# A change to a kernel

A Trainium2 kernel in Tile for eight cores. Each change is traced through the code before it is run; then its result is given, and at the end why.

## The inputs

From the reference program:

~~~python
kernel_name = 'mk_xattn_ffn_d1_seqx_r4_f7fc60'
~~~

The reference program's inputs, by name, type and shape, before any split over the cores:

~~~text
x: bfloat16 [4, 1024, 256]
ctx_768: bfloat16 [4, 154, 192]
L0_xattn_Wq: bfloat16 [256, 1024]
L0_xattn_Wk: bfloat16 [192, 1024]
L0_xattn_Wv: bfloat16 [192, 1024]
L0_xattn_Wo: bfloat16 [1024, 256]
L0_xattn_bo: bfloat16 [256]
L0_ffn_w_gate: bfloat16 [704, 256]
L0_ffn_w_up: bfloat16 [704, 256]
L0_ffn_w_down: bfloat16 [256, 704]
~~~

## The kernel

This version passes the check below.

~~~python
from concourse import mybir
import concourse.bass as bass
from concourse.masks import make_identity
F32 = mybir.dt.float32
BF = mybir.dt.bfloat16
U16 = mybir.dt.uint16
U32 = mybir.dt.uint32
ALU = mybir.AluOpType
ACT = mybir.ActivationFunctionType
AX = mybir.AxisListType
GROUP = [list(range(8))]
def input_shard_spec():
    eight = ("core_a", "core_b", "hbm")
    return {
        "x": (("core_a", "core_b"), "hbm", None),
        "ctx_768": (("core_a", "core_b"), None, None),
        "L0_ffn_w_gate": (eight, None),
        "L0_ffn_w_up": (eight, None),
        "L0_ffn_w_down": (eight, None),
    }
def kernel(tc, ins, outs):
    nc = tc.nc
    out = outs[0]
    x, ctx = ins["x"], ins["ctx_768"]
    Wq, Wk, Wv = ins["L0_xattn_Wq"], ins["L0_xattn_Wk"], ins["L0_xattn_Wv"]
    Wo, bo = ins["L0_xattn_Wo"], ins["L0_xattn_bo"]
    wg, wu, wd = ins["L0_ffn_w_gate"], ins["L0_ffn_w_up"], ins["L0_ffn_w_down"]
    T, MR = 4, 26
    EPS = 1e-5
    def bcast(ap, n):
        return ap.unsqueeze(len(ap.shape)).broadcast_to(list(ap.shape) + [n])
    with tc.sbuf_pool(name="const", bufs=1) as cp, tc.sbuf_pool(name="work", bufs=2) as wp, \
            tc.tile_pool(name="pd", bufs=2, space=bass.MemoryType.PSUM) as pd, \
            tc.tile_pool(name="pm", bufs=4, space=bass.MemoryType.PSUM) as pm, \
            nc.allow_low_precision("bf16 working precision"):
        x_sb = cp.tile([128, T, 256], BF, name="x_sb")
        nc.sync.dma_start(out=x_sb[:], in_=x[0].rearrange("(t p) c -> p t c", p=128))
        ctx_a = cp.tile([128, 192], BF, name="ctx_a")
        ctx_b = cp.tile([MR, 192], BF, name="ctx_b")
        nc.scalar.dma_start(out=ctx_a[:], in_=ctx[0, 0:128, :])
        nc.scalar.dma_start(out=ctx_b[:], in_=ctx[0, 128:154, :])
        wt = cp.tile([128, 704], BF, name="wt")
        nc.vector.memset(wt[:], 0.0)
        nc.gpsimd.dma_start(out=wt[0:88, 0:256], in_=wg[:, :])
        nc.gpsimd.dma_start(out=wt[0:88, 256:512], in_=wu[:, :])
        nc.gpsimd.dma_start(out=wt[96:128, :], in_=wd[:, :])
        wk_sb = cp.tile([96, 2, 1024], BF, name="wk_sb")
        nc.scalar.dma_start(out=wk_sb[:], in_=Wk.rearrange("(k p) d -> p k d", p=96))
        wq_sb = cp.tile([128, 2, 1024], BF, name="wq_sb")
        nc.sync.dma_start(out=wq_sb[:], in_=Wq.rearrange("(k p) d -> p k d", p=128))
        wv_sb = cp.tile([96, 2, 1024], BF, name="wv_sb")
        nc.sync.dma_start(out=wv_sb[:], in_=Wv.rearrange("(k p) d -> p k d", p=96))
        wo_sb = cp.tile([128, 8, 256], BF, name="wo_sb")
        nc.sync.dma_start(out=wo_sb[:], in_=Wo.rearrange("(k p) d -> p k d", p=128))
        bo_sb = cp.tile([128, 256], BF, name="bo_sb")
        nc.gpsimd.dma_start(out=bo_sb[:], in_=bo[:].unsqueeze(0).broadcast_to([128, 256]))
        ident = cp.tile([128, 128], BF, name="ident")
        make_identity(nc, ident[:])
        mhalf = cp.tile([128, 1], F32, name="mhalf")
        nc.vector.memset(mhalf[:], -0.5)
        wb = wt[:].rearrange("p (b j) -> p b j", j=16)
        w_amax = cp.tile([128, 44], F32, name="w_amax")
        nc.vector.tensor_reduce(out=w_amax[:], in_=wb, axis=AX.X, op=ALU.max, apply_absolute_value=True)
        w_s = cp.tile([128, 44], F32, name="w_s")
        nc.vector.tensor_scalar(w_s[:], w_amax[:], 1.0 / 6.0, 1e-12, op0=ALU.mult, op1=ALU.max)
        w_r = cp.tile([128, 44], F32, name="w_r")
        nc.vector.reciprocal(w_r[:], w_s[:])
        w_n = cp.tile([128, 704], F32, name="w_n")
        w_m = cp.tile([128, 704], F32, name="w_m")
        nb = w_n[:].rearrange("p (b j) -> p b j", j=16)
        nc.vector.scalar_tensor_tensor(out=nb, in0=wb, scalar=1.0 - 2.0 ** -22, in1=bcast(w_r[:], 16),
                                       op0=ALU.mult, op1=ALU.mult)
        nc.vector.tensor_scalar(w_m[:].bitcast(U32), w_n[:].bitcast(U32), 0x7F800000, None, op0=ALU.bitwise_and)
        nc.vector.tensor_scalar(w_m[:], w_m[:], 1.0, 1.5 * 2.0 ** 22, op0=ALU.max, op1=ALU.mult)
        nc.vector.tensor_tensor(w_n[:], w_n[:], w_m[:], op=ALU.add)
        nc.vector.tensor_tensor(w_n[:], w_n[:], w_m[:], op=ALU.subtract)
        w_q = cp.tile([128, 704], BF, name="w_q")
        nc.vector.tensor_tensor(
            w_q[0:88, 0:512].rearrange("p (w j b) -> p w b j", w=2, j=16),
            w_n[0:88, 0:512].rearrange("p (w b j) -> p w b j", w=2, j=16),
            bcast(w_s[0:88, 0:32].rearrange("p (w b) -> p w b", w=2), 16), op=ALU.mult)
        nc.vector.tensor_tensor(
            w_q[96:128, :].rearrange("p (j b) -> p b j", j=16),
            w_n[96:128, :].rearrange("p (b j) -> p b j", j=16),
            bcast(w_s[96:128, :], 16), op=ALU.mult)
        w_mine = cp.tile([128, 544], BF, name="w_mine")
        w_all = cp.tile([128, 8, 544], BF, name="w_all")
        tp = pm.tile([128, 544], BF, name="mm")
        for i in range(4):
            nc.tensor.transpose(tp[:, i * 88:(i + 1) * 88], w_q[0:88, i * 128:(i + 1) * 128], ident[0:88, 0:88])
        for i in range(6):
            w = 128 if i < 5 else 64
            nc.tensor.transpose(tp[0:w, 352 + i * 32:352 + (i + 1) * 32], w_q[96:128, i * 128:i * 128 + w],
                                ident[96:128, 96:128])
        nc.gpsimd.memset(w_mine[:], 0.0)
        nc.vector.tensor_copy(w_mine[:, 0:512], tp[:, 0:512])
        nc.vector.tensor_copy(w_mine[0:64, 512:544], tp[0:64, 512:544])
        def layernorm(dst, src, mv):
            st = wp.tile([128, 6], F32, name="bnst")
            nc.vector.bn_stats(st[:], src)
            nc.vector.bn_aggr(mv, st[:])
        def rstd_of(mv, n, name):
            ve = wp.tile([128, n], F32, name=name + "_ve")
            nc.vector.tensor_scalar(ve[:], mv[:, :, 1], EPS, None, op0=ALU.add)
            rs = wp.tile([128, n], F32, name=name + "_rs")
            nc.gpsimd.tensor_tensor(rs[:], ve[:], mhalf[:].broadcast_to([128, n]), op=ALU.pow)
            return rs
        mv1 = cp.tile([128, T, 2], F32, name="mv1")
        for t in range(T):
            layernorm(None, x_sb[:, t, :], mv1[:, t, :])
        rs1 = rstd_of(mv1, T, "ln1")
        xnT = cp.tile([128, 2, 512], BF, name="xnT")
        for t in range(T):
            xn = wp.tile([128, 256], BF, name="xn")
            nc.vector.tensor_scalar(xn[:], x_sb[:, t, :], mv1[:, t, 0:1], rs1[:, t:t + 1],
                                    op0=ALU.subtract, op1=ALU.mult)
            tp = pm.tile([128, 2, 128], BF, name="mm")
            for k in range(2):
                nc.tensor.transpose(tp[:, k, :], xn[:, k * 128:(k + 1) * 128], ident[:])
            nc.vector.tensor_copy(xnT[:, :, t * 128:(t + 1) * 128], tp[:])
        xb = cp.tile([128, T, 256], F32, name="xb")
        nc.gpsimd.tensor_tensor(xb[:], x_sb[:], bo_sb[:].unsqueeze(1).broadcast_to([128, T, 256]), op=ALU.add)
        ctxT = cp.tile([96, 2, 154], BF, name="ctxT")
        ctxR = cp.tile([96, 2, 4, 32], BF, name="ctxR")
        nc.gpsimd.memset(ctxR[:], 0.0)
        tp = pm.tile([128, 2, 256], BF, name="mm")
        for k in range(2):
            nc.tensor.transpose(tp[0:96, k, 0:128], ctx_a[:, k * 96:(k + 1) * 96], ident[:])
            nc.tensor.transpose(tp[0:96, k, 128:154], ctx_b[:, k * 96:(k + 1) * 96], ident[0:MR, 0:MR])
        nc.scalar.copy(ctxT[:], tp[0:96, :, 0:154])
        for k in range(2):
            nc.vector.tensor_copy(ctxR[:, k, :, 0:MR], ctxT[:, k, 128:154].unsqueeze(1).broadcast_to([96, 4, MR]))
        kT = cp.tile([128, 8, 128], BF, name="kT")
        kR = cp.tile([128, 8, 64], BF, name="kR")
        nc.gpsimd.memset(kR[:], 0.0)
        for c0 in range(0, 8, 2):
            pk = pm.tile([128, 2, 256], F32, name="mm")
            for c in (c0, c0 + 1):
                for k in range(2):
                    nc.tensor.matmul(pk[:, c - c0, 0:154], lhsT=wk_sb[:, k, c * 128:(c + 1) * 128], rhs=ctxT[:, k, :],
                                     start=(k == 0), stop=(k == 1))
            nc.scalar.copy(kT[:, c0:c0 + 2, :], pk[:, :, 0:128])
            nc.vector.tensor_copy(kR[0:64, c0:c0 + 2, 0:MR], pk[0:64, :, 128:154])
            nc.vector.tensor_copy(kR[64:128, c0:c0 + 2, 32:32 + MR], pk[64:128, :, 128:154])
        vM = cp.tile([128, 16, 65], BF, name="vM")
        vR = cp.tile([128, 4, 4, 65], BF, name="vR")
        nc.gpsimd.memset(vR[:], 0.0)
        nc.gpsimd.memset(vM[:, :, 64:65], 1.0)
        for j in range(4):
            nc.gpsimd.memset(vR[32 * j:32 * j + MR, :, j, 64:65], 1.0)
        for hf in range(2):
            pv = pm.tile([128, 512], F32, name="mm")
            for k in range(2):
                nc.tensor.matmul(pv[:], lhsT=ctxT[:, k, 0:128], rhs=wv_sb[:, k, hf * 512:(hf + 1) * 512],
                                 start=(k == 0), stop=(k == 1))
            nc.scalar.copy(vM[:, hf * 8:(hf + 1) * 8, 0:64], pv[:].rearrange("p (h d) -> p h d", d=64))
            pv = pm.tile([128, 512], F32, name="mm")
            for k in range(2):
                nc.tensor.matmul(pv[:], lhsT=ctxR[:, k].rearrange("p a b -> p (a b)"),
                                 rhs=wv_sb[:, k, hf * 512:(hf + 1) * 512], start=(k == 0), stop=(k == 1))
            pv4 = pv[:].rearrange("p (g j d) -> p g j d", g=2, j=4)
            for j in range(4):
                nc.vector.tensor_copy(vR[32 * j:32 * (j + 1), hf * 2:hf * 2 + 2, j, 0:64], pv4[32 * j:32 * (j + 1), :, j, :])
        attn = cp.tile([128, T, 1024], BF, name="attn")
        qT = cp.tile([128, 8, 512], BF, name="qT")
        etM = cp.tile([128, 16, 512], BF, name="etM")
        etR = cp.tile([128, 4, 512], BF, name="etR")
        for g2 in range(2):
            for c in range(g2 * 4, g2 * 4 + 4):
                pq = pm.tile([128, 512], F32, name="mm")
                for k in range(2):
                    nc.tensor.matmul(pq[:], lhsT=wq_sb[:, k, c * 128:(c + 1) * 128], rhs=xnT[:, k, :],
                                     start=(k == 0), stop=(k == 1))
                nc.vector.tensor_copy(qT[:, c, :], pq[:])
            pr = pd.tile([128, 2, 512], F32, name="dd")
            for gi in range(2):
                for i in range(2):
                    c = g2 * 4 + gi * 2 + i
                    nc.tensor.matmul(pr[64 * i:64 * (i + 1), gi, :], lhsT=kR[:, c, :], rhs=qT[:, c, :], start=True, stop=True)
            nc.scalar.activation(etR[:, g2 * 2:g2 * 2 + 2, :], pr[:], ACT.Exp, scale=0.125)
            for c in range(g2 * 4, g2 * 4 + 4):
                pdd = pd.tile([128, 2, 512], F32, name="dd")
                for i in range(2):
                    nc.tensor.matmul(pdd[:, i, :], lhsT=kT[64 * i:64 * (i + 1), c, :], rhs=qT[64 * i:64 * (i + 1), c, :],
                                     start=True, stop=True)
                nc.scalar.activation(etM[:, 2 * c:2 * c + 2, :], pdd[:], ACT.Exp, scale=0.125)
            for g in range(g2 * 2, g2 * 2 + 2):
                for t in range(T):
                    ts = slice(t * 128, (t + 1) * 128)
                    pa = pm.tile([128, 4, 65], F32, name="mm")
                    nc.tensor.matmul(pa[:].rearrange("p j d -> p (j d)"), lhsT=etR[:, g, ts],
                                     rhs=vR[:, g].rearrange("p j d -> p (j d)"), start=True, stop=False, skip_group_check=True)
                    for j in range(4):
                        h = 4 * g + j
                        nc.tensor.matmul(pa[:, j, :], lhsT=etM[:, h, ts], rhs=vM[:, h, :], start=False, stop=(j == 3),
                                         skip_group_check=True)
                    rr = wp.tile([128, 4], F32, name="rr")
                    nc.vector.reciprocal(rr[:], pa[:, :, 64])
                    nc.vector.tensor_tensor(attn[:, t, g * 256:(g + 1) * 256].rearrange("p (j d) -> p j d", j=4),
                                            pa[:, :, 0:64], bcast(rr[:], 64), op=ALU.mult)
        def quant(dst, src, B, nm):
            amax = wp.tile([128, B], F32, name=nm + "am")
            nc.vector.tensor_reduce(out=amax[:], in_=src.rearrange("p (j b) -> p b j", j=16), axis=AX.X, op=ALU.max,
                                    apply_absolute_value=True)
            s = wp.tile([128, B], F32, name=nm + "s")
            nc.vector.tensor_scalar(s[:], amax[:], 1.0 / 6.0, 1e-12, op0=ALU.mult, op1=ALU.max)
            sb = wp.tile([128, B], BF, name=nm + "sb")
            nc.gpsimd.tensor_copy(sb[:], s[:])
            r = wp.tile([128, B], BF, name=nm + "r")
            nc.vector.reciprocal(r[:], s[:])
            v = lambda ap: ap.rearrange("p (j b) -> p j b", j=16)
            bj = lambda ap: ap.unsqueeze(1).broadcast_to([128, 16, B])
            n = wp.tile([128, 16 * B], BF, name=nm + "n")
            nc.vector.tensor_tensor(v(n[:]), v(src), bj(r[:]), op=ALU.mult)
            m = wp.tile([128, 16 * B], BF, name=nm + "m")
            nc.vector.tensor_scalar(m[:].bitcast(U16), n[:].bitcast(U16), 0x7F80, None, op0=ALU.bitwise_and)
            nc.vector.tensor_scalar(m[:], m[:], 1.0, 96.0, op0=ALU.max, op1=ALU.mult)
            nc.vector.tensor_tensor(n[:], n[:], m[:], op=ALU.add)
            nc.vector.tensor_tensor(n[:], n[:], m[:], op=ALU.subtract)
            nc.vector.tensor_tensor(v(dst), v(n[:]), bj(sb[:]), op=ALU.mult)
        with tc.collective(replica_groups=GROUP, shared_outs=[w_all[:]], sems=1) as cc:
            cc.remote_dma_broadcast_einops(w_all[:], w_mine[:], remote_sem=cc.sems[0], repeat="R p f -> S p R f")
            cc.wait_inc(cc.sems[0], 16, acquire=[w_all[:]])
        o_mine = cp.tile([128, T, 256], BF, name="o_mine")
        o_all = [cp.tile([128, 8, 256], BF, name=f"o_all{t}") for t in range(T)]
        for t in range(T):
            tpa = pm.tile([128, 8, 128], BF, name="mm")
            for c in range(8):
                nc.tensor.transpose(tpa[:, c, :], attn[:, t, c * 128:(c + 1) * 128], ident[:])
            aT = wp.tile([128, 8, 128], BF, name="aT")
            nc.scalar.copy(aT[:], tpa[:])
            po = pm.tile([128, 256], F32, name="mm")
            for c in range(8):
                nc.tensor.matmul(po[:], lhsT=aT[:, c, :], rhs=wo_sb[:, c, :], start=(c == 0), stop=(c == 7))
            x1 = wp.tile([128, 256], F32, name="x1")
            nc.vector.tensor_tensor(x1[:], po[:], xb[:, t, :], op=ALU.add)
            mv2 = wp.tile([128, 1, 2], F32, name="mv2")
            layernorm(None, x1[:], mv2[:, 0, :])
            rs2 = rstd_of(mv2, 1, "ln2")
            xn2 = wp.tile([128, 256], BF, name="xn2")
            nc.vector.tensor_scalar(xn2[:].rearrange("p (j b) -> p b j", j=16), x1[:].rearrange("p (b j) -> p b j", j=16),
                                    mv2[:, 0, 0:1], rs2[:], op0=ALU.subtract, op1=ALU.mult)
            xq = wp.tile([128, 256], BF, name="xq")
            quant(xq[:], xn2[:], 16, "x")
            tpx = pm.tile([128, 2, 128], BF, name="mm")
            for k in range(2):
                nc.tensor.transpose(tpx[:, k, :], xq[:, k * 128:(k + 1) * 128], ident[:])
            xqT = wp.tile([128, 2, 128], BF, name="xqT")
            nc.scalar.copy(xqT[:], tpx[:])
            pgu = [pd.tile([128, 2, 512], F32, name="dd") for _ in range(2)]
            for w in range(2):
                for hf in range(2):
                    for k in range(2):
                        col = (w * 2 + k) * 88
                        nc.tensor.matmul(pgu[w][:, hf, 0:352].rearrange("p (r i) -> p r i", r=4), lhsT=xqT[:, k, :],
                                         rhs=w_all[:, hf * 4:(hf + 1) * 4, col:col + 88], start=(k == 0), stop=(k == 1))
            sg = wp.tile([128, 704], BF, name="sg")
            yy = wp.tile([128, 704], BF, name="yy")
            perm = lambda ap: ap.rearrange("p (j f b) -> p f b j", j=16, f=2)
            nat = lambda ap: ap[:, :, 0:352].rearrange("p f (b j) -> p f b j", j=16)
            for f in range(2):
                nc.scalar.activation(perm(sg[:])[:, f], nat(pgu[0])[:, f], ACT.Silu)
                nc.scalar.activation(perm(yy[:])[:, f], nat(pgu[1])[:, f], ACT.Identity)
            h = wp.tile([128, 704], BF, name="h")
            nc.vector.tensor_tensor(h[:], sg[:], yy[:], op=ALU.mult)
            hq = wp.tile([128, 704], BF, name="hq")
            quant(hq[:], h[:], 44, "h")
            tph = pm.tile([128, 6, 128], BF, name="mm")
            for c in range(6):
                w = 128 if c < 5 else 64
                nc.tensor.transpose(tph[0:w, c, :], hq[:, c * 128:c * 128 + w], ident[:])
            hT = wp.tile([128, 6, 128], BF, name="hT")
            nc.scalar.copy(hT[:, 0:5, :], tph[:, 0:5, :])
            nc.scalar.copy(hT[0:64, 5, :], tph[0:64, 5, :])
            pw = pm.tile([128, 256], F32, name="mm")
            for c in range(6):
                w = 128 if c < 5 else 64
                nc.tensor.matmul(pw[:].rearrange("p (r i) -> p r i", r=8), lhsT=hT[0:w, c, :],
                                 rhs=w_all[0:w, :, 352 + c * 32:352 + (c + 1) * 32], start=(c == 0), stop=(c == 5))
            nc.vector.tensor_tensor(o_mine[:, t, :], pw[:], x1[:], op=ALU.add)
        with tc.collective(replica_groups=GROUP, shared_outs=[o[:] for o in o_all], sems=T) as cc:
            for t in range(T):
                cc.remote_dma_broadcast_einops(o_all[t][:], o_mine[:, t, :], remote_sem=cc.sems[t], repeat="R p f -> S p R f")
            for t in range(T):
                cc.wait_inc(cc.sems[t], 16, acquire=[o_all[t][:]])
        ov = out[:, :, :].flatten().rearrange("(r t p c) -> t p r c", r=8, t=T, p=128)
        for t in range(T):
            nc.sync.dma_start(out=ov[t], in_=o_all[t][:])
~~~

## The check

Each version is built for the chip and then run in the instruction-level simulator with its race detector on. The run must end, and the outputs must be finite and agree with the reference within bounds. A version can fail by a data race, a semaphore race, a deadlock, NaN or inf, wrong values, a read of memory that it has not written, or a refusal by the build. The simulator fills memory that was never written with NaN and refuses most reads of bytes that still belong to an earlier tile. Tile gives a tile its slot at its first write; tiles of one tag take their slots in the order in which the code first writes them, while other ready work may be reordered; a deadlock over slots is found when the kernel is built.

## Change 1, to the kernel above

~~~diff
--- before.py
+++ after.py
@@ -31,7 +31,8 @@
         return ap.unsqueeze(len(ap.shape)).broadcast_to(list(ap.shape) + [n])
     with tc.sbuf_pool(name="const", bufs=1) as cp, tc.sbuf_pool(name="work", bufs=2) as wp, \
             tc.tile_pool(name="pd", bufs=2, space=bass.MemoryType.PSUM) as pd, \
-            tc.tile_pool(name="pm", bufs=4, space=bass.MemoryType.PSUM) as pm, \
+            tc.tile_pool(name="pq", bufs=2, space=bass.MemoryType.PSUM) as pqa, \
+            tc.tile_pool(name="pf", bufs=2, space=bass.MemoryType.PSUM) as pf, \
             nc.allow_low_precision("bf16 working precision"):
         x_sb = cp.tile([128, T, 256], BF, name="x_sb")
         nc.sync.dma_start(out=x_sb[:], in_=x[0].rearrange("(t p) c -> p t c", p=128))
@@ -39,11 +40,6 @@
         ctx_b = cp.tile([MR, 192], BF, name="ctx_b")
         nc.scalar.dma_start(out=ctx_a[:], in_=ctx[0, 0:128, :])
         nc.scalar.dma_start(out=ctx_b[:], in_=ctx[0, 128:154, :])
-        wt = cp.tile([128, 704], BF, name="wt")
-        nc.vector.memset(wt[:], 0.0)
-        nc.gpsimd.dma_start(out=wt[0:88, 0:256], in_=wg[:, :])
-        nc.gpsimd.dma_start(out=wt[0:88, 256:512], in_=wu[:, :])
-        nc.gpsimd.dma_start(out=wt[96:128, :], in_=wd[:, :])
         wk_sb = cp.tile([96, 2, 1024], BF, name="wk_sb")
         nc.scalar.dma_start(out=wk_sb[:], in_=Wk.rearrange("(k p) d -> p k d", p=96))
         wq_sb = cp.tile([128, 2, 1024], BF, name="wq_sb")
@@ -52,53 +48,33 @@
         nc.sync.dma_start(out=wv_sb[:], in_=Wv.rearrange("(k p) d -> p k d", p=96))
         wo_sb = cp.tile([128, 8, 256], BF, name="wo_sb")
         nc.sync.dma_start(out=wo_sb[:], in_=Wo.rearrange("(k p) d -> p k d", p=128))
+        wt = cp.tile([128, 704], BF, name="wt")
+        nc.vector.memset(wt[:], 0.0)
+        nc.gpsimd.dma_start(out=wt[0:88, 0:256], in_=wg[:, :])
+        nc.gpsimd.dma_start(out=wt[0:88, 256:512], in_=wu[:, :])
+        nc.gpsimd.dma_start(out=wt[96:128, :], in_=wd[:, :])
         bo_sb = cp.tile([128, 256], BF, name="bo_sb")
         nc.gpsimd.dma_start(out=bo_sb[:], in_=bo[:].unsqueeze(0).broadcast_to([128, 256]))
         ident = cp.tile([128, 128], BF, name="ident")
         make_identity(nc, ident[:])
         mhalf = cp.tile([128, 1], F32, name="mhalf")
         nc.vector.memset(mhalf[:], -0.5)
-        wb = wt[:].rearrange("p (b j) -> p b j", j=16)
-        w_amax = cp.tile([128, 44], F32, name="w_amax")
-        nc.vector.tensor_reduce(out=w_amax[:], in_=wb, axis=AX.X, op=ALU.max, apply_absolute_value=True)
-        w_s = cp.tile([128, 44], F32, name="w_s")
-        nc.vector.tensor_scalar(w_s[:], w_amax[:], 1.0 / 6.0, 1e-12, op0=ALU.mult, op1=ALU.max)
-        w_r = cp.tile([128, 44], F32, name="w_r")
-        nc.vector.reciprocal(w_r[:], w_s[:])
-        w_n = cp.tile([128, 704], F32, name="w_n")
-        w_m = cp.tile([128, 704], F32, name="w_m")
-        nb = w_n[:].rearrange("p (b j) -> p b j", j=16)
-        nc.vector.scalar_tensor_tensor(out=nb, in0=wb, scalar=1.0 - 2.0 ** -22, in1=bcast(w_r[:], 16),
-                                       op0=ALU.mult, op1=ALU.mult)
-        nc.vector.tensor_scalar(w_m[:].bitcast(U32), w_n[:].bitcast(U32), 0x7F800000, None, op0=ALU.bitwise_and)
-        nc.vector.tensor_scalar(w_m[:], w_m[:], 1.0, 1.5 * 2.0 ** 22, op0=ALU.max, op1=ALU.mult)
-        nc.vector.tensor_tensor(w_n[:], w_n[:], w_m[:], op=ALU.add)
-        nc.vector.tensor_tensor(w_n[:], w_n[:], w_m[:], op=ALU.subtract)
-        w_q = cp.tile([128, 704], BF, name="w_q")
-        nc.vector.tensor_tensor(
-            w_q[0:88, 0:512].rearrange("p (w j b) -> p w b j", w=2, j=16),
-            w_n[0:88, 0:512].rearrange("p (w b j) -> p w b j", w=2, j=16),
-            bcast(w_s[0:88, 0:32].rearrange("p (w b) -> p w b", w=2), 16), op=ALU.mult)
-        nc.vector.tensor_tensor(
-            w_q[96:128, :].rearrange("p (j b) -> p b j", j=16),
-            w_n[96:128, :].rearrange("p (b j) -> p b j", j=16),
-            bcast(w_s[96:128, :], 16), op=ALU.mult)
+        junk = cp.tile([128, 512], BF, name="junk")
+        nc.vector.memset(junk[:], 0.0)
+        kR = cp.tile([128, 8, 64], BF, name="kR")
+        ctxR = cp.tile([96, 2, 4, 32], BF, name="ctxR")
+        vM = cp.tile([128, 16, 65], BF, name="vM")
+        vR = cp.tile([128, 4, 4, 65], BF, name="vR")
         w_mine = cp.tile([128, 544], BF, name="w_mine")
-        w_all = cp.tile([128, 8, 544], BF, name="w_all")
-        tp = pm.tile([128, 544], BF, name="mm")
-        for i in range(4):
-            nc.tensor.transpose(tp[:, i * 88:(i + 1) * 88], w_q[0:88, i * 128:(i + 1) * 128], ident[0:88, 0:88])
-        for i in range(6):
-            w = 128 if i < 5 else 64
-            nc.tensor.transpose(tp[0:w, 352 + i * 32:352 + (i + 1) * 32], w_q[96:128, i * 128:i * 128 + w],
-                                ident[96:128, 96:128])
-        nc.gpsimd.memset(w_mine[:], 0.0)
-        nc.vector.tensor_copy(w_mine[:, 0:512], tp[:, 0:512])
-        nc.vector.tensor_copy(w_mine[0:64, 512:544], tp[0:64, 512:544])
-        def layernorm(dst, src, mv):
-            st = wp.tile([128, 6], F32, name="bnst")
-            nc.vector.bn_stats(st[:], src)
-            nc.vector.bn_aggr(mv, st[:])
+        nc.vector.memset(ctxR[:], 0.0)
+        nc.vector.memset(kR[:], 0.0)
+        nc.vector.memset(vR[:], 0.0)
+        nc.gpsimd.memset(vM[:, :, 64:65], 1.0)
+        for j in range(4):
+            nc.gpsimd.memset(vR[32 * j:32 * j + MR, :, j, 64:65], 1.0)
+        pj = pd.tile([128, 512], F32, name="dd")
+        for _ in range(8):
+            nc.tensor.matmul(pj[:], lhsT=junk[:, 0:128], rhs=junk[:], start=True, stop=True)
         def rstd_of(mv, n, name):
             ve = wp.tile([128, n], F32, name=name + "_ve")
             nc.vector.tensor_scalar(ve[:], mv[:, :, 1], EPS, None, op0=ALU.add)
@@ -106,24 +82,23 @@
             nc.gpsimd.tensor_tensor(rs[:], ve[:], mhalf[:].broadcast_to([128, n]), op=ALU.pow)
             return rs
         mv1 = cp.tile([128, T, 2], F32, name="mv1")
+        st1 = cp.tile([128, T, 6], F32, name="st1")
         for t in range(T):
-            layernorm(None, x_sb[:, t, :], mv1[:, t, :])
+            nc.vector.bn_stats(st1[:, t, :], x_sb[:, t, :])
+        for t in range(T):
+            nc.vector.bn_aggr(mv1[:, t, :], st1[:, t, :])
         rs1 = rstd_of(mv1, T, "ln1")
         xnT = cp.tile([128, 2, 512], BF, name="xnT")
         for t in range(T):
             xn = wp.tile([128, 256], BF, name="xn")
             nc.vector.tensor_scalar(xn[:], x_sb[:, t, :], mv1[:, t, 0:1], rs1[:, t:t + 1],
                                     op0=ALU.subtract, op1=ALU.mult)
-            tp = pm.tile([128, 2, 128], BF, name="mm")
+            tp = pf.tile([128, 2, 128], BF, name="ff")
             for k in range(2):
                 nc.tensor.transpose(tp[:, k, :], xn[:, k * 128:(k + 1) * 128], ident[:])
             nc.vector.tensor_copy(xnT[:, :, t * 128:(t + 1) * 128], tp[:])
-        xb = cp.tile([128, T, 256], F32, name="xb")
-        nc.gpsimd.tensor_tensor(xb[:], x_sb[:], bo_sb[:].unsqueeze(1).broadcast_to([128, T, 256]), op=ALU.add)
         ctxT = cp.tile([96, 2, 154], BF, name="ctxT")
-        ctxR = cp.tile([96, 2, 4, 32], BF, name="ctxR")
-        nc.gpsimd.memset(ctxR[:], 0.0)
-        tp = pm.tile([128, 2, 256], BF, name="mm")
+        tp = pf.tile([128, 2, 256], BF, name="ff")
         for k in range(2):
             nc.tensor.transpose(tp[0:96, k, 0:128], ctx_a[:, k * 96:(k + 1) * 96], ident[:])
             nc.tensor.transpose(tp[0:96, k, 128:154], ctx_b[:, k * 96:(k + 1) * 96], ident[0:MR, 0:MR])
@@ -131,158 +106,245 @@
         for k in range(2):
             nc.vector.tensor_copy(ctxR[:, k, :, 0:MR], ctxT[:, k, 128:154].unsqueeze(1).broadcast_to([96, 4, MR]))
         kT = cp.tile([128, 8, 128], BF, name="kT")
-        kR = cp.tile([128, 8, 64], BF, name="kR")
-        nc.gpsimd.memset(kR[:], 0.0)
         for c0 in range(0, 8, 2):
-            pk = pm.tile([128, 2, 256], F32, name="mm")
+            pk = pf.tile([128, 2, 256], F32, name="ff")
             for c in (c0, c0 + 1):
                 for k in range(2):
                     nc.tensor.matmul(pk[:, c - c0, 0:154], lhsT=wk_sb[:, k, c * 128:(c + 1) * 128], rhs=ctxT[:, k, :],
                                      start=(k == 0), stop=(k == 1))
             nc.scalar.copy(kT[:, c0:c0 + 2, :], pk[:, :, 0:128])
-            nc.vector.tensor_copy(kR[0:64, c0:c0 + 2, 0:MR], pk[0:64, :, 128:154])
-            nc.vector.tensor_copy(kR[64:128, c0:c0 + 2, 32:32 + MR], pk[64:128, :, 128:154])
-        vM = cp.tile([128, 16, 65], BF, name="vM")
-        vR = cp.tile([128, 4, 4, 65], BF, name="vR")
-        nc.gpsimd.memset(vR[:], 0.0)
-        nc.gpsimd.memset(vM[:, :, 64:65], 1.0)
-        for j in range(4):
-            nc.gpsimd.memset(vR[32 * j:32 * j + MR, :, j, 64:65], 1.0)
-        for hf in range(2):
-            pv = pm.tile([128, 512], F32, name="mm")
-            for k in range(2):
-                nc.tensor.matmul(pv[:], lhsT=ctxT[:, k, 0:128], rhs=wv_sb[:, k, hf * 512:(hf + 1) * 512],
-                                 start=(k == 0), stop=(k == 1))
-            nc.scalar.copy(vM[:, hf * 8:(hf + 1) * 8, 0:64], pv[:].rearrange("p (h d) -> p h d", d=64))
-            pv = pm.tile([128, 512], F32, name="mm")
-            for k in range(2):
-                nc.tensor.matmul(pv[:], lhsT=ctxR[:, k].rearrange("p a b -> p (a b)"),
-                                 rhs=wv_sb[:, k, hf * 512:(hf + 1) * 512], start=(k == 0), stop=(k == 1))
-            pv4 = pv[:].rearrange("p (g j d) -> p g j d", g=2, j=4)
-            for j in range(4):
-                nc.vector.tensor_copy(vR[32 * j:32 * (j + 1), hf * 2:hf * 2 + 2, j, 0:64], pv4[32 * j:32 * (j + 1), :, j, :])
+            nc.scalar.copy(kR[0:64, c0:c0 + 2, 0:MR], pk[0:64, :, 128:154])
+            nc.scalar.copy(kR[64:128, c0:c0 + 2, 32:32 + MR], pk[64:128, :, 128:154])
+        def make_v():
+            for hf in range(2):
+                pv = pf.tile([128, 512], F32, name="ff")
+                for k in range(2):
+                    nc.tensor.matmul(pv[:], lhsT=ctxT[:, k, 0:128], rhs=wv_sb[:, k, hf * 512:(hf + 1) * 512],
+                                     start=(k == 0), stop=(k == 1))
+                nc.vector.tensor_copy(vM[:, hf * 8:(hf + 1) * 8, 0:64], pv[:].rearrange("p (h d) -> p h d", d=64))
+                pv = pf.tile([128, 512], F32, name="ff")
+                for k in range(2):
+                    nc.tensor.matmul(pv[:], lhsT=ctxR[:, k].rearrange("p a b -> p (a b)"),
+                                     rhs=wv_sb[:, k, hf * 512:(hf + 1) * 512], start=(k == 0), stop=(k == 1))
+                pv4 = pv[:].rearrange("p (g j d) -> p g j d", g=2, j=4)
+                for j in range(4):
+                    nc.vector.tensor_copy(vR[32 * j:32 * (j + 1), hf * 2:hf * 2 + 2, j, 0:64], pv4[32 * j:32 * (j + 1), :, j, :])
         attn = cp.tile([128, T, 1024], BF, name="attn")
-        qT = cp.tile([128, 8, 512], BF, name="qT")
-        etM = cp.tile([128, 16, 512], BF, name="etM")
-        etR = cp.tile([128, 4, 512], BF, name="etR")
-        for g2 in range(2):
-            for c in range(g2 * 4, g2 * 4 + 4):
-                pq = pm.tile([128, 512], F32, name="mm")
-                for k in range(2):
-                    nc.tensor.matmul(pq[:], lhsT=wq_sb[:, k, c * 128:(c + 1) * 128], rhs=xnT[:, k, :],
-                                     start=(k == 0), stop=(k == 1))
-                nc.vector.tensor_copy(qT[:, c, :], pq[:])
-            pr = pd.tile([128, 2, 512], F32, name="dd")
-            for gi in range(2):
-                for i in range(2):
-                    c = g2 * 4 + gi * 2 + i
-                    nc.tensor.matmul(pr[64 * i:64 * (i + 1), gi, :], lhsT=kR[:, c, :], rhs=qT[:, c, :], start=True, stop=True)
-            nc.scalar.activation(etR[:, g2 * 2:g2 * 2 + 2, :], pr[:], ACT.Exp, scale=0.125)
-            for c in range(g2 * 4, g2 * 4 + 4):
-                pdd = pd.tile([128, 2, 512], F32, name="dd")
-                for i in range(2):
-                    nc.tensor.matmul(pdd[:, i, :], lhsT=kT[64 * i:64 * (i + 1), c, :], rhs=qT[64 * i:64 * (i + 1), c, :],
-                                     start=True, stop=True)
-                nc.scalar.activation(etM[:, 2 * c:2 * c + 2, :], pdd[:], ACT.Exp, scale=0.125)
-            for g in range(g2 * 2, g2 * 2 + 2):
-                for t in range(T):
+        def attention(hh, after_q=None):
+            n0 = hh * 256
+            qT = wp.tile([128, 8, 256], BF, name="qT")
+            etM = wp.tile([128, 16, 256], BF, name="etM")
+            etR = wp.tile([128, 4, 256], BF, name="etR")
+            for q4 in range(2):
+                pq = pqa.tile([128, 4, 256], F32, name="qa")
+                for i in range(4):
+                    c = q4 * 4 + i
+                    for k in range(2):
+                        nc.tensor.matmul(pq[:, i, :], lhsT=wq_sb[:, k, c * 128:(c + 1) * 128], rhs=xnT[:, k, n0:n0 + 256],
+                                         start=(k == 0), stop=(k == 1))
+                if q4 == 0:
+                    nc.vector.tensor_copy(qT[:, q4 * 4:q4 * 4 + 4, :], pq[:])
+                else:
+                    nc.scalar.copy(qT[:, q4 * 4:q4 * 4 + 4, :], pq[:])
+            for g2 in range(2):
+                for c in range(g2 * 4, g2 * 4 + 4):
+                    pdd = [pd.tile([128, 512], F32, name="dd")] * 2
+                    for i in range(2):
+                        nc.tensor.matmul(pdd[i][:, i * 256:(i + 1) * 256], lhsT=kT[64 * i:64 * (i + 1), c, :],
+                                         rhs=qT[64 * i:64 * (i + 1), c, :], start=True, stop=True)
+                    nc.scalar.activation(etM[:, 2 * c:2 * c + 2, :].rearrange("p a n -> p (a n)"), pdd[0][:], ACT.Exp, scale=0.125)
+                pr = pd.tile([128, 2, 256], F32, name="dd")
+                for gi in range(2):
+                    for i in range(2):
+                        c = g2 * 4 + gi * 2 + i
+                        nc.tensor.matmul(pr[64 * i:64 * (i + 1), gi, :], lhsT=kR[:, c, :], rhs=qT[:, c, :], start=True, stop=True)
+                nc.scalar.activation(etR[:, g2 * 2:g2 * 2 + 2, :], pr[:], ACT.Exp, scale=0.125)
+                if after_q is not None and g2 == 0:
+                    after_q()
+                for t in range(2):
                     ts = slice(t * 128, (t + 1) * 128)
-                    pa = pm.tile([128, 4, 65], F32, name="mm")
-                    nc.tensor.matmul(pa[:].rearrange("p j d -> p (j d)"), lhsT=etR[:, g, ts],
-                                     rhs=vR[:, g].rearrange("p j d -> p (j d)"), start=True, stop=False, skip_group_check=True)
-                    for j in range(4):
-                        h = 4 * g + j
-                        nc.tensor.matmul(pa[:, j, :], lhsT=etM[:, h, ts], rhs=vM[:, h, :], start=False, stop=(j == 3),
-                                         skip_group_check=True)
-                    rr = wp.tile([128, 4], F32, name="rr")
-                    nc.vector.reciprocal(rr[:], pa[:, :, 64])
-                    nc.vector.tensor_tensor(attn[:, t, g * 256:(g + 1) * 256].rearrange("p (j d) -> p j d", j=4),
-                                            pa[:, :, 0:64], bcast(rr[:], 64), op=ALU.mult)
+                    pa = pqa.tile([128, 2, 512], F32, name="qa")
+                    for gi in range(2):
+                        g = g2 * 2 + gi
+                        nc.tensor.matmul(pa[:, gi, 0:260], lhsT=etR[:, g, ts],
+                                         rhs=vR[:, g].rearrange("p j d -> p (j d)"), start=True, stop=False, skip_group_check=True)
+                        for j in range(4):
+                            h = 4 * g + j
+                            nc.tensor.matmul(pa[:, gi, j * 65:(j + 1) * 65], lhsT=etM[:, h, ts], rhs=vM[:, h, :], start=False,
+                                             stop=(j == 3), skip_group_check=True)
+                    pav = pa[:, :, 0:260].rearrange("p g (j d) -> p g j d", j=4)
+                    rr = wp.tile([128, 2, 4], F32, name="rr")
+                    nc.vector.reciprocal(rr[:], pav[:, :, :, 64])
+                    nc.vector.tensor_tensor(
+                        attn[:, hh * 2 + t, g2 * 512:(g2 + 1) * 512].rearrange("p (g j d) -> p g j d", g=2, j=4),
+                        pav[:, :, :, 0:64], bcast(rr[:], 64), op=ALU.mult)
+        def lockstep(*gens):
+            gens = list(gens)
+            while gens:
+                for g in list(gens):
+                    try:
+                        next(g)
+                    except StopIteration:
+                        gens.remove(g)
         def quant(dst, src, B, nm):
             amax = wp.tile([128, B], F32, name=nm + "am")
             nc.vector.tensor_reduce(out=amax[:], in_=src.rearrange("p (j b) -> p b j", j=16), axis=AX.X, op=ALU.max,
                                     apply_absolute_value=True)
+            yield
             s = wp.tile([128, B], F32, name=nm + "s")
             nc.vector.tensor_scalar(s[:], amax[:], 1.0 / 6.0, 1e-12, op0=ALU.mult, op1=ALU.max)
+            yield
             sb = wp.tile([128, B], BF, name=nm + "sb")
             nc.gpsimd.tensor_copy(sb[:], s[:])
             r = wp.tile([128, B], BF, name=nm + "r")
             nc.vector.reciprocal(r[:], s[:])
+            yield
             v = lambda ap: ap.rearrange("p (j b) -> p j b", j=16)
             bj = lambda ap: ap.unsqueeze(1).broadcast_to([128, 16, B])
             n = wp.tile([128, 16 * B], BF, name=nm + "n")
             nc.vector.tensor_tensor(v(n[:]), v(src), bj(r[:]), op=ALU.mult)
+            yield
             m = wp.tile([128, 16 * B], BF, name=nm + "m")
             nc.vector.tensor_scalar(m[:].bitcast(U16), n[:].bitcast(U16), 0x7F80, None, op0=ALU.bitwise_and)
+            yield
             nc.vector.tensor_scalar(m[:], m[:], 1.0, 96.0, op0=ALU.max, op1=ALU.mult)
+            yield
             nc.vector.tensor_tensor(n[:], n[:], m[:], op=ALU.add)
+            yield
             nc.vector.tensor_tensor(n[:], n[:], m[:], op=ALU.subtract)
+            yield
             nc.vector.tensor_tensor(v(dst), v(n[:]), bj(sb[:]), op=ALU.mult)
-        with tc.collective(replica_groups=GROUP, shared_outs=[w_all[:]], sems=1) as cc:
-            cc.remote_dma_broadcast_einops(w_all[:], w_mine[:], remote_sem=cc.sems[0], repeat="R p f -> S p R f")
-            cc.wait_inc(cc.sems[0], 16, acquire=[w_all[:]])
+            yield
+        w_all = cp.tile([128, 8, 544], BF, name="w_all")
+        w_q = cp.tile([128, 704], BF, name="w_q")
+        def weight_quant():
+            wb = wt[:].rearrange("p (b j) -> p b j", j=16)
+            w_amax = cp.tile([128, 44], F32, name="w_amax")
+            nc.vector.tensor_reduce(out=w_amax[:], in_=wb, axis=AX.X, op=ALU.max, apply_absolute_value=True)
+            w_s = cp.tile([128, 44], F32, name="w_s")
+            nc.vector.tensor_scalar(w_s[:], w_amax[:], 1.0 / 6.0, 1e-12, op0=ALU.mult, op1=ALU.max)
+            w_r = cp.tile([128, 44], F32, name="w_r")
+            nc.vector.reciprocal(w_r[:], w_s[:])
+            nc.vector.tensor_scalar(w_r[:], w_r[:], 1.0 - 2.0 ** -22, None, op0=ALU.mult)
+            w_n = cp.tile([128, 704], F32, name="w_n")
+            w_m = cp.tile([128, 704], F32, name="w_m")
+            nb = w_n[:].rearrange("p (b j) -> p b j", j=16)
+            nc.gpsimd.tensor_tensor(nb, wb, bcast(w_r[:], 16), op=ALU.mult)
+            nc.vector.tensor_scalar(w_m[:].bitcast(U32), w_n[:].bitcast(U32), 0x7F800000, None, op0=ALU.bitwise_and)
+            nc.vector.tensor_scalar(w_m[:], w_m[:], 1.0, 1.5 * 2.0 ** 22, op0=ALU.max, op1=ALU.mult)
+            nc.gpsimd.tensor_tensor(w_n[:], w_n[:], w_m[:], op=ALU.add)
+            nc.gpsimd.tensor_tensor(w_n[:], w_n[:], w_m[:], op=ALU.subtract)
+            nc.vector.tensor_tensor(
+                w_q[0:88, 0:512].rearrange("p (w j b) -> p w b j", w=2, j=16),
+                w_n[0:88, 0:512].rearrange("p (w b j) -> p w b j", w=2, j=16),
+                bcast(w_s[0:88, 0:32].rearrange("p (w b) -> p w b", w=2), 16), op=ALU.mult)
+            nc.vector.tensor_tensor(
+                w_q[96:128, :].rearrange("p (j b) -> p b j", j=16),
+                w_n[96:128, :].rearrange("p (b j) -> p b j", j=16),
+                bcast(w_s[96:128, :], 16), op=ALU.mult)
+        def weight_share():
+            tp = pf.tile([128, 544], BF, name="ff")
+            for i in range(4):
+                nc.tensor.transpose(tp[:, i * 88:(i + 1) * 88], w_q[0:88, i * 128:(i + 1) * 128], ident[0:88, 0:88])
+            for i in range(6):
+                w = 128 if i < 5 else 64
+                nc.tensor.transpose(tp[0:w, 352 + i * 32:352 + (i + 1) * 32], w_q[96:128, i * 128:i * 128 + w],
+                                    ident[96:128, 96:128])
+            nc.gpsimd.memset(w_mine[:], 0.0)
+            nc.vector.tensor_copy(w_mine[:, 0:512], tp[:, 0:512])
+            nc.vector.tensor_copy(w_mine[0:64, 512:544], tp[0:64, 512:544])
+            with tc.collective(replica_groups=GROUP, shared_outs=[w_all[:]], sems=1) as cc:
+                cc.remote_dma_broadcast_einops(w_all[:], w_mine[:], remote_sem=cc.sems[0], repeat="R p f -> S p R f")
+                cc.wait_inc(cc.sems[0], 16, acquire=[w_all[:]])
+        xb = cp.tile([128, T, 256], F32, name="xb")
+        x1s = cp.tile([128, T, 256], F32, name="x1s")
         o_mine = cp.tile([128, T, 256], BF, name="o_mine")
-        o_all = [cp.tile([128, 8, 256], BF, name=f"o_all{t}") for t in range(T)]
-        for t in range(T):
-            tpa = pm.tile([128, 8, 128], BF, name="mm")
+        xqTs = cp.tile([128, T, 2, 128], BF, name="xqTs")
+        def post_attention(t):
+            tpa = pf.tile([128, 8, 128], BF, name="ff")
             for c in range(8):
                 nc.tensor.transpose(tpa[:, c, :], attn[:, t, c * 128:(c + 1) * 128], ident[:])
             aT = wp.tile([128, 8, 128], BF, name="aT")
             nc.scalar.copy(aT[:], tpa[:])
-            po = pm.tile([128, 256], F32, name="mm")
+            yield
+            po = pf.tile([128, 256], F32, name="ff")
             for c in range(8):
                 nc.tensor.matmul(po[:], lhsT=aT[:, c, :], rhs=wo_sb[:, c, :], start=(c == 0), stop=(c == 7))
-            x1 = wp.tile([128, 256], F32, name="x1")
-            nc.vector.tensor_tensor(x1[:], po[:], xb[:, t, :], op=ALU.add)
+            x1 = x1s[:, t, :]
+            nc.vector.tensor_tensor(x1, po[:], xb[:, t, :], op=ALU.add)
+            yield
             mv2 = wp.tile([128, 1, 2], F32, name="mv2")
-            layernorm(None, x1[:], mv2[:, 0, :])
+            st = wp.tile([128, 6], F32, name="bnst")
+            nc.vector.bn_stats(st[:], x1)
+            yield
+            nc.vector.bn_aggr(mv2[:, 0, :], st[:])
+            yield
             rs2 = rstd_of(mv2, 1, "ln2")
+            yield
             xn2 = wp.tile([128, 256], BF, name="xn2")
-            nc.vector.tensor_scalar(xn2[:].rearrange("p (j b) -> p b j", j=16), x1[:].rearrange("p (b j) -> p b j", j=16),
+            nc.vector.tensor_scalar(xn2[:].rearrange("p (j b) -> p b j", j=16), x1.rearrange("p (b j) -> p b j", j=16),
                                     mv2[:, 0, 0:1], rs2[:], op0=ALU.subtract, op1=ALU.mult)
+            yield
             xq = wp.tile([128, 256], BF, name="xq")
-            quant(xq[:], xn2[:], 16, "x")
-            tpx = pm.tile([128, 2, 128], BF, name="mm")
+            yield from quant(xq[:], xn2[:], 16, "x")
+            tpx = pf.tile([128, 2, 128], BF, name="ff")
             for k in range(2):
                 nc.tensor.transpose(tpx[:, k, :], xq[:, k * 128:(k + 1) * 128], ident[:])
-            xqT = wp.tile([128, 2, 128], BF, name="xqT")
-            nc.scalar.copy(xqT[:], tpx[:])
-            pgu = [pd.tile([128, 2, 512], F32, name="dd") for _ in range(2)]
+            nc.scalar.copy(xqTs[:, t], tpx[:])
+            yield
+        def ffn(t):
+            xqT = xqTs[:, t]
+            dsts = []
+            perm = lambda ap: ap.rearrange("p (j f b) -> p f b j", j=16, f=2)
             for w in range(2):
-                for hf in range(2):
+                d = wp.tile([128, 704], BF, name="sgyy"[2 * w:2 * w + 2])
+                dsts.append(d)
+                for f in range(2):
+                    pg = pf.tile([128, 352], F32, name="ff")
                     for k in range(2):
                         col = (w * 2 + k) * 88
-                        nc.tensor.matmul(pgu[w][:, hf, 0:352].rearrange("p (r i) -> p r i", r=4), lhsT=xqT[:, k, :],
-                                         rhs=w_all[:, hf * 4:(hf + 1) * 4, col:col + 88], start=(k == 0), stop=(k == 1))
-            sg = wp.tile([128, 704], BF, name="sg")
-            yy = wp.tile([128, 704], BF, name="yy")
-            perm = lambda ap: ap.rearrange("p (j f b) -> p f b j", j=16, f=2)
-            nat = lambda ap: ap[:, :, 0:352].rearrange("p f (b j) -> p f b j", j=16)
-            for f in range(2):
-                nc.scalar.activation(perm(sg[:])[:, f], nat(pgu[0])[:, f], ACT.Silu)
-                nc.scalar.activation(perm(yy[:])[:, f], nat(pgu[1])[:, f], ACT.Identity)
+                        nc.tensor.matmul(pg[:].rearrange("p (r i) -> p r i", r=4), lhsT=xqT[:, k, :],
+                                         rhs=w_all[:, f * 4:(f + 1) * 4, col:col + 88], start=(k == 0), stop=(k == 1))
+                    nc.scalar.activation(perm(d[:])[:, f], pg[:].rearrange("p (b j) -> p b j", j=16),
+                                         ACT.Silu if w == 0 else ACT.Identity)
+                    yield
             h = wp.tile([128, 704], BF, name="h")
-            nc.vector.tensor_tensor(h[:], sg[:], yy[:], op=ALU.mult)
+            nc.vector.tensor_tensor(h[:], dsts[0][:], dsts[1][:], op=ALU.mult)
+            yield
             hq = wp.tile([128, 704], BF, name="hq")
-            quant(hq[:], h[:], 44, "h")
-            tph = pm.tile([128, 6, 128], BF, name="mm")
+            yield from quant(hq[:], h[:], 44, "h")
+            tph = pf.tile([128, 6, 128], BF, name="ff")
             for c in range(6):
                 w = 128 if c < 5 else 64
                 nc.tensor.transpose(tph[0:w, c, :], hq[:, c * 128:c * 128 + w], ident[:])
             hT = wp.tile([128, 6, 128], BF, name="hT")
             nc.scalar.copy(hT[:, 0:5, :], tph[:, 0:5, :])
             nc.scalar.copy(hT[0:64, 5, :], tph[0:64, 5, :])
-            pw = pm.tile([128, 256], F32, name="mm")
+            yield
+            pw = pf.tile([128, 256], F32, name="ff")
             for c in range(6):
                 w = 128 if c < 5 else 64
                 nc.tensor.matmul(pw[:].rearrange("p (r i) -> p r i", r=8), lhsT=hT[0:w, c, :],
                                  rhs=w_all[0:w, :, 352 + c * 32:352 + (c + 1) * 32], start=(c == 0), stop=(c == 5))
-            nc.vector.tensor_tensor(o_mine[:, t, :], pw[:], x1[:], op=ALU.add)
-        with tc.collective(replica_groups=GROUP, shared_outs=[o[:] for o in o_all], sems=T) as cc:
-            for t in range(T):
-                cc.remote_dma_broadcast_einops(o_all[t][:], o_mine[:, t, :], remote_sem=cc.sems[t], repeat="R p f -> S p R f")
-            for t in range(T):
-                cc.wait_inc(cc.sems[t], 16, acquire=[o_all[t][:]])
-        ov = out[:, :, :].flatten().rearrange("(r t p c) -> t p r c", r=8, t=T, p=128)
-        for t in range(T):
-            nc.sync.dma_start(out=ov[t], in_=o_all[t][:])
+            nc.vector.tensor_tensor(o_mine[:, t, :], pw[:], x1s[:, t, :], op=ALU.add)
+            yield
+        o_all = [cp.tile([128, 8, 2, 256], BF, name=f"o_all{t}") for t in range(2)]
+        ov = out[:, :, :].flatten().rearrange("(r u t p c) -> u p r t c", r=8, u=2, t=2, p=128)
+        def send(hh):
+            with tc.collective(replica_groups=GROUP, shared_outs=[o_all[hh][:]], sems=1) as cc:
+                cc.remote_dma_broadcast_einops(o_all[hh][:], o_mine[:, 2 * hh:2 * hh + 2, :], remote_sem=cc.sems[0],
+                                               repeat="R p t f -> S p R t f")
+                cc.wait_inc(cc.sems[0], 16, acquire=[o_all[hh][:]])
+            nc.sync.dma_start(out=ov[hh][:, :, 0], in_=o_all[hh][:, :, 0])
+            nc.scalar.dma_start(out=ov[hh][:, :, 1], in_=o_all[hh][:, :, 1])
+        weight_quant()
+        nc.gpsimd.tensor_tensor(xb[:], x_sb[:], bo_sb[:].unsqueeze(1).broadcast_to([128, T, 256]), op=ALU.add)
+        attention(0, make_v)
+        weight_share()
+        lockstep(post_attention(0), post_attention(1))
+        attention(1)
+        lockstep(ffn(0), ffn(1))
+        send(0)
+        lockstep(post_attention(2), post_attention(3))
+        lockstep(ffn(2), ffn(3))
+        send(1)
~~~

### Trace

1. Hunks in order.
 a. Pool `pm` (4 slots) becomes `pqa` (tag qa, 2 slots) and `pf` (tag ff, 2 slots).
 b. The loads of `wt` move below the loads of `wo_sb`.
 c. Weight quantisation moves into `weight_quant` and `weight_share`; `junk` and eight matmuls into `pj` (tag dd) are added. The memsets of `ctxR`, `kR` and `vR` move to the front, on Vector.
 d. `layernorm` is inlined with `st1`; transposes and K use tag ff; the `kR` copies go to Scalar; V is wrapped in `make_v`.
 e. `attention(hh)` works on 256 tokens; `pq` is [128,4,256], `pdd` a single [128,512], `pr` [128,2,256], `pa` [128,2,512].
 f. `quant`, `post_attention` and `ffn` become generators stepped by `lockstep`; `x1s` and `xqTs` keep values between them.
 g. `send(hh)` replaces the four-semaphore collective with one per half.

2. PSUM space. Tag dd: `pj` is 512*4 = 2048 B, `pdd` 2048 B, `pr` 2*256*4 = 2048 B, so 2 slots take 2 banks. Tag qa: `pq` is 4*256*4 = 4096 B and `pa` 2*512*4 = 4096 B, so 2 slots take 4 banks. Tag ff: the largest are `pk` and `pv` in F32 and `tpa` in BF, 2048 B each, so 2 banks. The sum is 8, exactly full. It fits.

3. SBUF grows by little: `o_all` stays 2*8192 B, `x1s` adds 4096, `xqTs` 2048, `junk` 1024, while `qT`, `etM` and `etR` move to two slots of half size. Nothing approaches the limit.

4. Are the early tiles written before they are read? `junk` gets its memset before the matmuls. `vR` is zeroed on Vector, then Pool writes the ones at `vR[32 * j:32 * j + MR, :, j, 64:65]`; Tile tracks the overlap. Rows 32j+26..32j+31 of column 64 stay 0 by the memset, and columns 0:64 of those rows come from `ctxR`, whose padding is zero. `xb` is written before `post_attention(0)`. `w_all` is acquired in `weight_share`, ahead of `ffn`. `pj` is never read, which leaves only a slot to release.

5. Weight arithmetic. `w_r` is scaled by 1-2^-22 first, then Pool forms `nb` from BF and F32 inputs in SBUF. The old instruction scaled `wb` first. The product still sits a little below the exact quotient, with a rounding in another place; no systematic shift follows. Pool touches no PSUM here: `w_n`, `w_m`, `wb` and `w_r` are all SBUF.

6. Query projection. For q4=0, i=0..3 writes `pq[:, i, :]`, 1 KiB each: i=0,1 in the first bank, i=2,3 in the second. The start of i=1 clears the bits of i=0's bank, but both matmuls of i=0 are issued before it and nothing adds to i=0 again. All have K=128, so one row tile. Closed by the loop nesting, with k inside i.

7. Main scores, c=0, hh=0. `pdd = [pd.tile([128, 512], F32, name="dd")] * 2` makes one tile referenced twice, so `pdd[0]` and `pdd[1]` are the same single bank.
 - i=0: `lhsT=kT[0:64, 0, :]`, `rhs=qT[0:64, 0, :]`, output columns 0:256, bytes 0..1023.
 - i=1: `lhsT=kT[64:128, 0, :]`, `rhs=qT[64:128, 0, :]`, output columns 256:512, bytes 1024..2047.
 The operands begin at partitions 0 and 64 with K=64, so the two matmuls are on different, disjoint row tiles of the array. Both write all 128 output partitions of one bank.
 In the earlier kernel `pdd` was [128,2,512] F32, 4096 B, so `pdd[:, i, :]` gave each row tile its own bank. Now they share one.

8. Does anything order these two? No other engine touches the tile between them; the only possible order is TensorE's queue. The Trainium skill's page "PSUM — Partial Sum Buffer" says different row tiles cannot access one PSUM bank at the same time, that software must synchronise them, and that disjoint columns do not help. "TensorE: Matmul & The Clock Gate" gives a start difference of about 4 ns for matmuls on distinct row groups, with 256 columns streaming in each, so they overlap. Tile gives two TensorE instructions queue order only, which does not suffice across row tiles. Disjoint columns do keep the accumulation bits harmless: each group is one matmul with `start=True, stop=True`. The overlap of bank accesses remains, and the Exp waits for both without separating them. This recurs for c=0..7 in both halves: 16 pairs.

9. Is there a counterexample in the unchanged code? `weight_share` writes one bank from `w_q[0:88]` and from `w_q[96:128]`. K=88 needs more than a 64-row tile, so it takes the full array height, which overlaps row group 96..127; those two cannot run side by side as disjoint tiles. Step 7 has 64 and 64 with no overlap, so this does not clear it. `pr` uses K=128 with column tiles at output partitions 0 and 64, which is the allowed kind.

10. Context product. `pa[:, gi, 0:260]` starts the bank for group g, then four matmuls add into columns j*65..j*65+64. gi=0 and gi=1 lie in banks of their own, since 512*4 = 2048 B. `make_v` runs at g2=0 before the first `pa`, so `vM` and `vR` are filled. `ts` is 0:128 or 128:256 within the 256-wide `etM`; `attn[:, hh*2+t]` covers t=0..3. Indices agree.

11. Slots under `lockstep`. Round one of `post_attention(0)` and (1): tpa0 and tpa1 take both ff slots, each released by its Scalar copy. Round two: po0 and po1, released by the adds. Last: tpx0 and tpx1. Each `wp` tag takes one tile per generator, with two slots for two generators. In `ffn` the `pg` tiles are each written and drained within one step; `sg` and `yy` have two slots each. `x1s` and `xqTs` are indexed by t, so no slot is recycled while needed. In `attention`, pq0, pq1, pa(t=0), pa(t=1) pass through qa in order, each freed by its readers. No cycle appears.

12. Output. `send(0)` shares t=0,1 after both `ffn` generators end; `send(1)` uses its own `o_all[1]`. `ov` splits (r u t p c), so `ov[hh][:, :, 0]` is p r c, matching `o_all[hh][:, :, 0]`. Each wait is for 16 on one semaphore of its own collective. These places hold.

13. Weighing. One fault stands: the paired score matmuls from row tiles 0 and 64 into one bank, with nothing between them. It is met in the first `attention(0)`, on every schedule that keeps the pair adjacent. The uncertainty is whether the detector treats two TensorE row tiles as a bank conflict. The forecast is a PSUM bank conflict.

Verdict before the run: it fails with a data race (chance of passing: 14 in 100).

### Result

The version failed with a data race.

~~~text
concourse.bass_interp.WorkerRaceCondition: Worker process crashed during simulation: 1 (exit code 1), 2 (exit code 1), 3 (exit code 1), 4 (exit code 1), 5 (exit code 1), 6 (exit code 1), 7 (exit code 1), 8 (exit code 1)
Worker 1 raised bass_rust.PsumBankConflict: PSUM bank conflict (core 0): PE WRITE(dd_291) and the earlier PE WRITE(dd_291) both use PSUM bank 1, partitions 0-31, and nothing orders them: the earlier instruction is PE instruction #98 and engine PE is only synchronized with PE instructions through #80. PSUM collision: two Tensor Engine matmuls from different row tiles (stationary operands at SBUF partitions 0 and 64, tiling mode 64x128) write the same PSUM bank quadrant (partitions 0-127 and 0-127) without ordering. The PE array runs different row tiles of one tiling mode concurrently; on trn2 t [cut]
Prior Instruction I-292 :  PE Matmult wait:S[DVE_88]>=34 out=[dt.float32@dd_291_set:[[512, 128], [1, 256]]] in=[dt.bfloat16@qT_268_set:[[2048, 64], [1, 256]], dt.bfloat16@kT_209_set:[[1024, 64], [1, 128]]] start_tensor_calc=True stop_tensor_calc=True tile_size=(64, 128) tile_position=(0, 0) ldweights=False  layer=timed_kernel
Current Instruction I-293 :  PE Matmult out=[dt.float32@dd_291_set+256:[[512, 128], [1, 256]]] in=[dt.bfloat16@qT_268_set+131072:[[2048, 64], [1, 256]], dt.bfloat16@kT_209_set+65536:[[1024, 64], [1, 128]]] start_tensor_calc=True stop_tensor_calc=True tile_size=(64, 128) tile_position=(64, 0) ldweights=False  update:S[PE_88]+=2 layer=timed_kernel
Prior Instruction Traceback:
File "kernel.py", line 342, in kernel
attention(0, make_v)
File "kernel.py", line 153, in attention
nc.tensor.matmul(pdd[i][:, i * 256:(i + 1) * 256], lhsT=kT[64 * i:64 * (i + 1), c, :],
~~~

## Trying a fix

Steps 7 and 8 found this fault. PE #98 (I-293, row tile 64, kT and qT from partition 64) writes dd_291 in bank 1 beside I-292 of row tile 0, with PE known only through #80. Each row tile needs its own bank; dd already has two slots.

~~~diff
--- before.py
+++ after.py
@@ -149,9 +149,10 @@
             for g2 in range(2):
                 for c in range(g2 * 4, g2 * 4 + 4):
-                    pdd = [pd.tile([128, 512], F32, name="dd")] * 2
+                    pdd = [pd.tile([128, 512], F32, name="dd") for _ in range(2)]
                     for i in range(2):
                         nc.tensor.matmul(pdd[i][:, i * 256:(i + 1) * 256], lhsT=kT[64 * i:64 * (i + 1), c, :],
                                          rhs=qT[64 * i:64 * (i + 1), c, :], start=True, stop=True)
-                    nc.scalar.activation(etM[:, 2 * c:2 * c + 2, :].rearrange("p a n -> p (a n)"), pdd[0][:], ACT.Exp, scale=0.125)
+                    for i in range(2):
+                        nc.scalar.activation(etM[:, 2 * c + i, :], pdd[i][:, i * 256:(i + 1) * 256], ACT.Exp, scale=0.125)
                 pr = pd.tile([128, 2, 256], F32, name="dd")
                 for gi in range(2):
~~~

Two live tiles occupy different banks, so rows 0 and 64 no longer meet. The next pair reuses a slot only after its Exp. Each Exp reads just the 256 columns written. Tag dd still takes 2 banks and the total stays 8. Both slots are needed per pair, but each frees through its own Exp, so no cycle forms. The remaining risk is a later fault, in the collectives or the weight rounding, that this early stop hid. Chance of passing: 85 in 100.

The patched version passed the check.

The pass confirms that two `pdd` tiles cure the fault: each row tile writes its own bank. It does not show the kernel's behaviour on a chip, where it was not run. The try wrote "PE #98 (I-293"; #98 is the earlier write, I-292. The patch gives up the single Exp per `c`, now two, and one pair fills both dd slots, so the next pair cannot be written ahead. Nothing else needs mending.

## Why change 1 failed

The deciding rule is in the message and in the Trainium skill's page "PSUM — Partial Sum Buffer": different row tiles must not write one bank at once, and software must order them. Before the change `pdd` was [128, 2, 512], so `pdd[:, i, :]` gave each row tile its own bank. The page measured error 1004 at four or more fp32 columns per matmul; with 256 here, the same is to be expected on a chip.

The trace in hindsight. Steps 7 and 8 decided it and hold. The 16 pairs recount correctly, and so does the bank sum of 2+4+2 = 8, which the patched version keeps.

Step 11 undercounts: "pq0, pq1, pa(t=0), pa(t=1) pass through qa". Each half takes six such tiles, two `pq` and two `pa` for each of the two `g2` trips; the finding of no cycle is unaffected, and the patched version built and passed.

Step 9 rested on an inference, that K=88 takes the full array height. The first result did not test it, since the reported conflict is another pair. The kernel before the change and the patched version both write those transposes into one bank, and both passed the check. The first result settles the doubt in step 13: the detector does report two row tiles as a bank conflict. No second fault appeared behind it.

To carry over. When a PSUM tile is shrunk so that matmuls of different row tiles (here with operands starting at partitions 0 and 64) share it, count the bytes per row tile: two row tiles of one tiling mode that write the same partitions of one 2 KiB bank can collide even on disjoint columns, unless something other than queue order separates them. A list built with `[tile] * 2` is one tile.
